# A change to a kernel

A Trainium2 kernel in raw Bass. Each change is traced through the code before it is run; then its result is given, and at the end why.

## The inputs

From the reference program:

~~~python
kernel_name = 'mk_seq_postln_d1_jaxref_r4_83cfb6'
~~~

The reference program's inputs, by name, type and shape:

~~~text
L0_attn_x: float32 [2, 4096, 256]
L0_attn_WA: float32 [16, 256]
L0_attn_WB: float32 [16, 256]
L0_attn_WC: float32 [256, 16]
L0_attn_WD: float32 [256, 256]
L0_attn_bD: float32 [256]
L0_attn_Wg: float32 [256, 256]
L0_attn_bg: float32 [256]
L0_ffn_attention_mask: float32 [4, 1, 1024, 1024]
L0_ffn_position_ids: int32 [4, 1024]
L0_ffn_router_w: float32 [256, 1]
L0_ffn_router_b: float32 [1]
L0_ffn_wq: float32 [256, 256]
L0_ffn_wk: float32 [256, 256]
L0_ffn_wv: float32 [256, 256]
L0_ffn_wo: float32 [256, 256]
L0_ffn_w1: float32 [256, 1024]
L0_ffn_w2: float32 [1024, 256]
L0_ffn_ln1: float32 [256]
L0_ffn_ln2: float32 [256]
~~~

## The kernel

This version passes the check below. Parts that the changes do not touch are left out, as marked.

~~~python
from contextlib import ExitStack
import numpy as np
import concourse.bass as bass
from concourse import mybir
ALU = mybir.AluOpType
ACT = mybir.ActivationFunctionType
F32 = mybir.dt.float32
BF16 = mybir.dt.bfloat16
I32 = mybir.dt.int32
X = mybir.AxisListType.X
P = 128
B, S, D = 2, 4096, 256
N = 16
F = 1024
H, HD = 16, 16
KD = D // P
T = 4
GT = T * P
NG = S // GT
U = 4
LOOPS = NG // U
BROW = 32
K = S // 8
MS = 1024
C = K // P
LN_EPS = 1e-5
RMS_EPS = 1e-6
ROPE_BASE = 10000.0
DIGIT = 4
CAND = 2 ** DIGIT - 1
ROUNDS = 32 // DIGIT
VALS = 6
SLOTS = 6
ER = SLOTS * HD
HG = 4
HP = 32
TURNS = H // HG
UNITS = C * HG
AHEAD = 4
S_BANKS = (0, 1, 6, 7)
LAG = 8
FB = F // P
SIGN = -2 ** 31
MAGIC = 1.5 * 2.0 ** 23
# ... lines 45 to 47 left out
PI_MAX = float(np.nextafter(np.float32(np.pi), np.float32(0)))
INV_FREQ = [float(v) for v in np.float32(1.0) / np.power(np.float32(ROPE_BASE), np.arange(0, HD, 2, dtype=np.float32) / np.float32(HD))]
def before(turn, u, j):
    return turn * (U // 2) + (u + 1 - j) // 2
class Steps:
    def __init__(self, eng, sem):
        self.eng, self.sem, self.base, self.k, self.reg, self.per = eng, sem, 0, 0, None, 0
# ... lines 55 to 57 left out
    def done(self, ins):
        self.k += 1
        ins.then_inc(self.sem, 1)
        return self.value()
    def link(self, ins):
        self.eng.wait_ge(self.sem, self.done(ins))
    def enter(self, reg, per):
        self.base, self.k, self.reg, self.per = self.base + self.k, 0, reg, per
    def leave(self, trips):
        assert self.k == self.per, (self.k, self.per)
        self.base, self.k, self.reg = self.base + trips * self.per, 0, None
def build(nc, x_in, WA, WB, WC, WD, bD, Wg, bg, mask_in, pos_in, router_w, router_b,
          wq, wk, wv, wo, w1, w2, ln1, ln2, out):
    with ExitStack() as ctx:
        def sb(name, shape, dt=F32):
            return ctx.enter_context(nc.sbuf_tensor(name, shape, dt))
        def sem(name):
            return ctx.enter_context(nc.semaphore(name))
        def sems(name, n=2):
            return [sem(f"{name}{i}") for i in range(n)]
        mt_dram = [nc.dram_tensor(f"mt_scratch{b}", (MS, K), F32, kind="Internal").ap() for b in range(B)]
        x1_dram = nc.dram_tensor("x1_scratch", (B * S, D), F32, kind="Internal").ap()
        ps = ctx.enter_context(nc.psum_tensor("ps", [P, 8, 512], F32))
# ... lines 81 to 97 left out
        arena = sb("arena", [P, (U + 4) * T * D])
# ... lines 99 to 101 left out
        arena2 = sb("arena2", [P, 9216])
# ... lines 103 to 113 left out
        W = sb("W", [P, B, NG, T])
        ident_b = sb("ident_b", [P, P], BF16)
# ... lines 116 to 158 left out
        w2_sb = sb("w2_sb", [P, FB, D])
# ... lines 160 to 168 left out
        m_k = [big[:, b * C * K:(b + 1) * C * K].rearrange("p (c k) -> p c k", c=C) for b in range(B)]
        prT = [big[:, n * 2048:(n + 1) * 2048].rearrange("p (h c n) -> p h c n", h=HG, c=C) for n in range(2)]
        hidden_sb = big[:, :].rearrange("p (f n) -> p f n", f=FB)
        big2 = sb("big2", [P, MS // P // 2, K])
        ms = [sb(f"ms{b}", [P, 6, C]) for b in range(B)]
        hn = wgdT[:, :, :].rearrange("p k (h d) -> p (k h) d", h=2)
        hnT = sb("hnT", [P, KD, K])
        qk = sb("qk", [P, C, 2 * D])
        onT = sb("onT", [P, H // HG, K])
        rope_a = onT[:, 0:2, :]
        rope_b = arena2[:, 1024:2048].rearrange("p (c n) -> p c n", c=2)
        v_sb = [sb(f"v_sb{b}", [P, C, D]) for b in range(B)]
        e_rest = arena2[:, 4096:5120].rearrange("p (e n) -> p e n", e=2)
        e_sb = [arena2[:, 5120 + e * 1536:6656 + e * 1536].bitcast(BF16).rearrange(
            "p (m h s k) -> p m h s k", m=2, h=H, s=SLOTS) for e in range(2)]
        qkT = [arena[:, 4096 * m:4096 * (m + 1)].bitcast(BF16)[0:ER, 0:H * K].rearrange("r (h n) -> r h n", h=H)
               for m in range(2)]
# ... lines 186 to 207 left out
        x_sel_in = sems("x_sel_in")
# ... lines 209 to 211 left out
        mT_ready = sems("mT_ready")
        mT_stored = sems("mT_stored")
# ... lines 214 to 216 left out
        ms_ready = sems("ms_ready")
        rms_ready = sems("rms_ready")
        hn_ready = sems("hn_ready")
        hnT_done = sems("hnT_done")
        hnT_ready = sems("hnT_ready")
# ... lines 222 to 227 left out
        trig_ready = sems("trig_ready")
        rope_ready = sems("rope_ready")
        e_parts = sem("e_parts")
        e_ready = sem("e_ready")
        eT_done = [sem(f"eT_done{n}") for n in range(4)]
        qT_ready = sem("qT_ready")
        kT_ready = sem("kT_ready")
# ... lines 235 to 248 left out
        w2_done = sems("w2_done")
        x2_ready = sems("x2_ready")
# ... lines 251 to 286 left out
        def hg_is(hg, n):
            return isinstance(hg, int) and hg == n
# ... lines 289 to 306 left out
        def _(sp):
            sp.dma_start(wraw[:, 0, :, :], Wg.rearrange("(h e) d -> e h d", e=P)).then_inc(w_loaded, 16)
            sp.dma_start(wraw[:, 1, :, :], WD.rearrange("(h e) d -> e h d", e=P)).then_inc(w_loaded, 16)
            sp.dma_start(wab_raw[:, 0, :], WA).then_inc(w_loaded, 16)
            sp.dma_start(wab_raw[:, 1, :], WB).then_inc(w_loaded, 16)
            sp.dma_start(wc_raw[:, :, :], WC.rearrange("(h e) n -> e h n", e=P)).then_inc(w_loaded, 16)
            for u in range(U):
                sp.dma_start(x_sb[u][:, :, :], xin_rows[u]).then_inc(x_loaded[u], 16)
            bgr, bDr = (v.rearrange("(a d) -> a d", a=1).broadcast_to((3, D)) for v in (bg, bD))
            sp.dma_start(bias_row[:, 0:D], bgr).then_inc(w_loaded, 16)
            sp.dma_start(bias_row[:, D:2 * D], bDr).then_inc(w_loaded, 16)
            sp.dma_start(rw_row[:, :], router_w.rearrange("d a -> a d").broadcast_to((P, D))).then_inc(w_loaded, 16)
            sp.dma_start(rb_col[:, :], router_b.rearrange("(a d) -> a d", a=1).broadcast_to((P, 1))).then_inc(w_loaded, 16)
            sp.dma_start(wqk[:, :, 0:D], wq.rearrange("(k p) n -> p k n", p=P)).then_inc(w2_loaded, 16)
            sp.dma_start(wqk[:, :, D:2 * D], wk.rearrange("(k p) n -> p k n", p=P)).then_inc(w2_loaded, 16)
            sp.dma_start(wv_sb[:, :, :], wv.rearrange("(k p) n -> p k n", p=P)).then_inc(w2_loaded, 16)
            sp.dma_start(w1_sb[:, :, :], w1.rearrange("(k p) f -> p k f", p=P)).then_inc(w2_loaded, 16)
            sp.dma_start(w2_sb[:, :, :], w2.rearrange("(f p) n -> p f n", p=P)).then_inc(w2_loaded, 16)
            with nc.allow_non_contiguous_dma("two short columns"):
                sp.dma_start(ln_col[:, 0, :], ln1.rearrange("(k p) -> p k", p=P)).then_inc(w2_loaded, 16)
                sp.dma_start(ln_col[:, 1, :], ln2.rearrange("(k p) -> p k", p=P)).then_inc(w2_loaded, 16)
            sp.wait_ge(zeroed, 1)
            wo_v = wo.rearrange("(g h e) n -> h e g n", h=HG, e=HD)
            for h in range(HG):
                sp.dma_start(wo_pad[h * HP:h * HP + HD, :, :], wo_v[h]).then_inc(w2_loaded, 16)
            for b in range(B):
                def body(i, more, b=b):
                    turn = i + b * LOOPS
                    for u in range(U):
                        j, G = u % 2, U * turn + u
                        if more:
                            sp.wait_ge(s_ready, (G + 1) * 2)
                            sp.wait_ge(xT_done[1], G + 1)
                            sp.dma_start(x_sb[u][:, :, :], xin_rows[G + U]).then_inc(x_loaded[u], 16)
                        sp.wait_ge(x1_ready, (G + 1) * T)
                        sp.dma_start(x1_rows[G], x1_sb[j][:, :, :]).then_inc(x1_stored[b][j], 16)
                        sp.wait_ge(ob_ready, (G + 1) * T)
                        sp.dma_start(out_rows[G], ob_sb[j][:, :, :]).then_inc(ob_stored[b][j], 16)
                if b < B - 1:
                    with sp.Fori(0, LOOPS) as i:
                        body(i, True)
                else:
                    with sp.Fori(0, LOOPS - 1) as i:
                        body(i, True)
                    body(LOOPS - 1, False)
            for b in range(B):
                for h in range(2):
                    sp.wait_ge(mT_ready[b], (h + 1) * MS // P // 2)
                    sp.dma_start(mt_dram[b].rearrange("(h n p) q -> h p n q", p=P, h=2)[h],
                                 big2[:, :, :]).then_inc(mT_stored[b], 16)
            for b in range(B):
                for j in range(2):
                    sp.wait_ge(ob_stored[b][j], 16 * NG // 2)
            sp.wait_ge(scattered, 16 * B * C)
        @block.gpsimd
        def _(pool):
# ... lines 363 to 412 left out
            def gather(dst, table, index, signal):
                pool.indirect_dma_start(out=dst, out_offset=None, in_=table,
                                        in_offset=bass.IndirectOffsetOnAxis(ap=index, axis=0)).then_inc(signal, 16)
            def rsqrt(dst, src, ready, n, signal):
                pool.wait_ge(ready, n)
                pool.tensor_tensor(dst, src, minus_half[:, 0:C], ALU.pow).then_inc(signal, 1)
            mask_rows = mask_in.rearrange("a o s t -> (a o s) t")
            pos_rows = pos_in.rearrange("a (s o) -> (a s) o", o=1)
# ... lines 421 to 424 left out
            for b in range(B):
                for c in range(C):
                    gather(x_sel[b][:, c, :], x1_dram, row_x[:, b, c:c + 1], x_sel_in[b])
                for c in range(C):
                    gather(m_rows[b][:, c, :], mask_rows, row_m[:, b, c:c + 1], m_rows_in[b])
                for c in range(C):
                    gather(pos_i[:, b, c:c + 1], pos_rows, row_m[:, b, c:c + 1], pos_in_s[b])
                rsqrt(ms[b][:, 2, :], ms[b][:, 1, :], ms_ready[b], 1, rms_ready[b])
            pool.wait_ge(mT_done[0], MS // P)
            for b in range(B):
                pool.wait_ge(mT_stored[b], 32)
                for c in range(C):
                    gather(m_k[b][:, c, :], mt_dram[b], row_t[:, b, c:c + 1], m_k_in[b])
            for b in range(B):
# ... lines 439 to 464 left out
        def _(pe):
# ... lines 466 to 550 left out
            def turn_mask_rows(b):
                pe.wait_ge(m_rows_in[b], 16 * C)
                for n in range(MS // P):
                    if n >= 2:
                        pe.wait_ge(mT_ready[b], n - 1)
                    elif b > 0:
                        pe.wait_ge(mT_ready[b - 1], MS // P)
                    for c in range(C):
                        mm = pe.transpose(ps[:, n % 2, c * P:(c + 1) * P], m_rows[b][:, c, n * P:(n + 1) * P], ident[:, :])
                    mm.then_inc(mT_done[b], 1)
            def turn_mask_columns(b):
                pe.wait_ge(m_k_in[b], 16 * C)
                pe.wait_ge(qT_ready, C * 2)
                for c in range(C):
                    if c >= 2:
                        pe.wait_ge(nm_ready[b], c - 1)
                    elif b > 0:
                        pe.wait_ge(nm_ready[b - 1], C)
                    for k in range(C):
                        mm = pe.transpose(ps[:, c % 2, k * P:(k + 1) * P], m_k[b][:, k, c * P:(c + 1) * P], ident[:, :])
                    mm.then_inc(nm_done[b], 1)
            def turn_hn(b, first):
                for k in range(KD):
                    for c in range(C):
                        pe.wait_ge(hn_ready[b], first + c + 1)
                        mm = pe.transpose(ps[:, 2 + k, c * P:(c + 1) * P], hn[:, c, k * P:(k + 1) * P], ident[:, :])
                    mm.then_inc(hnT_done[b], 1)
            def project(b):
                pe.wait_ge(hnT_ready[b], KD)
                for c in range(C):
                    if c >= 2:
                        pe.wait_ge(qk_ready[b], c - 1)
                        pe.wait_ge(v_ready[b], c - 1)
                    for k in range(KD):
                        mm = pe.matmul(ps[:, 4 + c % 2, :], hnT[:, k, c * P:(c + 1) * P], wqk[:, k, :],
                                       start=(k == 0), stop=(k == KD - 1))
                    mm.then_inc(qk_done[b], 1)
                    for k in range(KD):
                        mm = pe.matmul(ps[:, 6 + c % 2, 0:D], hnT[:, k, c * P:(c + 1) * P], wv_sb[:, k, :],
                                       start=(k == 0), stop=(k == KD - 1))
                    mm.then_inc(v_done[b], 1)
            psb = ps[:, :, :].bitcast(BF16)
            def turn_split(b):
                with pe.Fori(0, C // 2) as i:
                    for e in range(2):
                        done = 2 * i + e + b * C
                        pe.wait_ge(e_ready, (done + 1) * 2)
                        for m in range(2):
                            for half in range(2):
                                pe.wait_ge((qT_ready, kT_ready)[m], done * 2)
                                for h in range(8):
                                    mm = pe.transpose(psb[0:ER, 2 * m + half, h * P:(h + 1) * P],
                                                      e_sb[e][:, m, 8 * half + h, :, :], ident_b[:, :])
                                mm.then_inc(eT_done[2 * m + half], 1)
            def attention(b):
                pe.wait_ge(nm_ready[B - 1], C)
                pe.wait_ge(v_ready[B - 1], C)
                pe.wait_ge(qT_ready, (b + 1) * C * 2)
                pe.wait_ge(kT_ready, (b + 1) * C * 2)
                if b > 0:
                    pe.wait_ge(x2_ready[b - 1], C)
                pe.wait_ge(zeroed, 3)
                def scores(hg, u):
# ... lines 614 to 617 left out
                    pe.matmul(ps[:, S_BANKS[u % AHEAD], :], qkT[0][:, bass.ds(hg * HG + h, 1), c * P:(c + 1) * P],
                              qkT[1][:, bass.ds(hg * HG + h, 1), :], start=True, stop=True).then_inc(s_done, 1)
                def turn_probs(hg, u):
                    n = unit_number(b, hg, u)
# ... lines 622 to 627 left out
                    mm.then_inc(prT_done, 1)
                def values(hg, c, half):
                    turn = hg + b * TURNS
                    if half == 0:
                        for par in range(2):
                            pe.wait_ge(prT_copied[par], turn * (UNITS // 2) + 2 * (c + 1))
                        if c == 0:
                            pe.wait_ge(v_cur_ready, turn + 1)
                            if not first(b, hg):
                                pe.wait_ge(onT_ready, turn)
                    for k in range(half * C // 2, (half + 1) * C // 2):
                        for h in range(HG):
                            mm = pe.matmul(ps[h * HP:(h + 1) * HP, 4, c * P:(c + 1) * P],
                                           v_cur[:, k, h, :], prT[c % 2][:, h, k, :],
                                           start=(k == 0), stop=(k == C - 1))
                    if half == 1:
                        mm.then_inc(pv_done, 1)
                        pe.wait_ge(rinv_ready, turn * 2 * C + 2 * c + 2)
                        pe.transpose(ps[:, 5, c * P:(c + 1) * P], rinv_w[:, c, :, :], ident[:, :]).then_inc(rT_done, 1)
# ... lines 647 to 668 left out
            def project_out(b):
                pe.wait_ge(onT_ready, (b + 1) * TURNS)
                for c in range(C):
                    for g in range(H // HG):
                        mm = pe.matmul(ps[:, 6 + c // 2, (c % 2) * D:(c % 2 + 1) * D], onT[:, g, c * P:(c + 1) * P],
                                       wo_pad[:, g, :], start=(g == 0), stop=(g == H // HG - 1))
                    mm.then_inc(wo_done[b], 1)
            def feed_forward(b):
                pe.wait_ge(hnT_ready[b], 2 * KD)
                for f in range(FB):
                    if f >= 2:
                        pe.wait_ge(gelu_ready[b], f - 1)
                    for k in range(KD):
                        mm = pe.matmul(ps[:, 4 + f % 2, :], w1_sb[:, k, f * P:(f + 1) * P], hnT[:, k, :],
                                       start=(k == 0), stop=(k == KD - 1))
                    mm.then_inc(h1_done[b], 1)
                pe.wait_ge(gelu_ready[b], FB)
                for c in range(C):
                    for f in range(FB):
                        mm = pe.matmul(ps[:, 0 + c // 2, (c % 2) * D:(c % 2 + 1) * D], hidden_sb[:, f, c * P:(c + 1) * P],
                                       w2_sb[:, f, :], start=(f == 0), stop=(f == FB - 1))
                    mm.then_inc(w2_done[b], 1)
            turn_hn(0, 0)
            project(0)
            turn_mask_rows(0)
            turn_mask_rows(1)
            pe.wait_ge(mT_ready[1], MS // P)
            turn_split(0)
            turn_mask_columns(0)
            pe.wait_ge(kT_ready, C * 2)
            turn_hn(1, 0)
            project(1)
            turn_mask_columns(1)
            for b in range(B):
                attention(b)
                project_out(b)
                turn_hn(b, C)
                if b < B - 1:
                    pe.wait_ge(hnT_ready[b], 2 * KD)
                    turn_split(b + 1)
                    pe.wait_ge(qT_ready, (b + 2) * C * 2)
                feed_forward(b)
        @block.scalar
        def _(act):
            act.wait_ge(wt_done, 1)
            for c in range(KD):
                act.copy(wgdT[:, c, :], ps[:, c, :]).then_inc(wt_copied, 1)
            act.copy(wcT[:, :], ps[0:N, 3, 0:D]).then_inc(wt_copied, 1)
            for b in range(B):
                with act.Fori(0, LOOPS) as i:
                    turn = i + b * LOOPS
                    def copy_xT(u):
                        j, G = u % 2, U * turn + u
                        for c in range(KD):
                            act.wait_ge(xT_done[c], G + 1)
                            if c == 0:
                                act.wait_ge(gd_done, 2 * G - 2 if u else 2 * G)
                            act.copy(xT[j][:, c, :], ps[:, c, :]).then_inc(xT_copied[j], 1)
                    def recurrence(u):
                        j = u % 2
# ... lines 729 to 752 left out
            def copy_hnT(b, first):
                for k in range(KD):
                    act.wait_ge(hnT_done[b], first + k + 1)
                    act.copy(hnT[:, k, :], ps[:, 2 + k, :]).then_inc(hnT_ready[b], 1)
            def copy_qk(b):
                for c in range(C):
                    act.wait_ge(qk_done[b], c + 1)
                    if b > 0:
                        act.wait_ge(e_ready, 2 * C * b)
                    act.copy(qk[:, c, :], ps[:, 4 + c % 2, :]).then_inc(qk_ready[b], 1)
            def sines(b):
                act.wait_ge(angle_ready[b], 1)
                act.activation(trig[b][:, 4, :, :], trig[b][:, 3, :, :], ACT.Sin)
                act.activation(trig[b][:, 5, :, :], trig[b][:, 3, :, :], ACT.Sin, scale=0.5).then_inc(sin_ready[b], 1)
            def copy_mask_rows(b):
                for n in range(MS // P):
                    act.wait_ge(mT_done[b], n + 1)
                    if n == MS // P // 2:
                        act.wait_ge(mT_stored[b], 16)
                    elif b > 0 and n == 0:
                        act.wait_ge(mT_stored[b - 1], 32)
                    act.mul(big2[:, n % (MS // P // 2), :], ps[:, n % 2, :], -1.0).then_inc(mT_ready[b], 1)
            def split(b):
                with act.Fori(0, C // 2) as i:
                    for e in range(2):
                        done = 2 * i + e + b * C
                        q, k = e_sb[e][:, 0, :, :, :], e_sb[e][:, 1, :, :, :]
                        h2 = e_sb[e][:, :, :, 0:1, :].broadcast_to((P, 2, H, 2, HD))
                        act.wait_ge(e_parts, 2 * done + 1)
                        act.copy(q[:, :, 2:5:2, :], h2[:, 0])
                        act.copy(k[:, :, 1:6:4, :], h2[:, 1])
                        act.wait_ge(e_parts, 2 * done + 2)
                        act.copy(q[:, :, 1, :], q[:, :, 3, :])
                        act.copy(k[:, :, 2, :], k[:, :, 3, :]).then_inc(e_ready, 1)
                        for half in range(2):
                            act.wait_ge(eT_done[half], done + 1)
                            act.copy(qkT[0][:, 8 * half:8 * half + 8, bass.ds((2 * i + e) * P, P)],
                                     ps[:, :, :].bitcast(BF16)[0:ER, half, :].rearrange("r (h n) -> r h n", h=8)
                                     ).then_inc(qT_ready, 1)
            def attention(b):
                def exponentials(hg, u):
                    c, h = units[u]
                    n = unit_number(b, hg, u)
                    act.wait_ge(sm_ready, n + 1)
                    if not first(b, hg) or u >= 4:
                        act.wait_ge(prT_done, n - 3)
                    if h == 0 and not first(b, hg):
                        act.wait_ge(rinv_ready, (hg + b * TURNS) * 2 * C - 2 * C + 2 * c + 1)
                    act.activation(pr[u % 4][:, 0:K - 1], sm[u % 4][:, 0:K - 1], ACT.Exp,
                                   bias=nmax[:, c, h:h + 1], scale=-1.0,
                                   accum_out=rsum[:, c, h:h + 1]).then_inc(pr_ready, 1)
                def copy_heads(hg):
                    turn = hg + b * TURNS
                    act.wait_ge(pv_done, turn * C + C)
                    if not first(b, hg):
                        act.wait_ge(onT_ready, turn)
                    act.copy(oT[:, :], ps[:, 4, :]).then_inc(oT_ready, 1)
                def turn_body(hg):
                    for u in range(UNITS):
                        exponentials(hg, u)
                        if u == 6 and not hg_is(hg, 0):
                            copy_heads(hg - 1)
                        if u % 2 == 0 and u >= 2:
                            copy_probs(act, act.copy, b, hg, u - 2)
                        elif u == 0 and not hg_is(hg, 0):
                            copy_probs(act, act.copy, b, hg - 1, UNITS - 2)
                    if hg_is(hg, TURNS - 1):
                        copy_probs(act, act.copy, b, hg, UNITS - 2)
                        copy_heads(hg)
                all_turns(act, turn_body)
            def hidden(b):
                for f in range(FB):
                    act.wait_ge(h1_done[b], f + 1)
                    if b > 0 and f == 0:
                        act.wait_ge(w2_done[b - 1], C)
                    act.activation(hidden_sb[:, f, :], ps[:, 4 + f % 2, :], ACT.Gelu_apprx_tanh).then_inc(gelu_ready[b], 1)
            copy_hnT(0, 0)
            copy_qk(0)
# ... lines 831 to 837 left out
            for b in range(B):
                attention(b)
                copy_hnT(b, KD)
                if b < B - 1:
                    split(b + 1)
                hidden(b)
        @block.vector
        def _(dve):
            step = Steps(dve, dve_step)
# ... lines 847 to 1065 left out
            def mean_square(b, sums, out_):
                for c in range(C):
                    last = step.done(dve.tensor_tensor_reduce(
                        rope_a[:, c // 2, (c % 2) * D:(c % 2 + 1) * D], x_sel[b][:, c, :], x_sel[b][:, c, :], 1.0, 0.0, ALU.mult, ALU.add,
                        ms[b][:, sums, c:c + 1]))
                dve.wait_ge(dve_step, last)
                dve.tensor_scalar(ms[b][:, out_, :], ms[b][:, sums, :], 1.0 / D, RMS_EPS, ALU.mult,
                                  ALU.add).then_inc(ms_ready[b], 1)
            def normalised(b, col, n):
                dve.wait_ge(rms_ready[b], n)
                for c in range(C):
                    dve.tensor_scalar(hn[:, c, :], x_sel[b][:, c, :], ms[b][:, col, c:c + 1], None,
                                      ALU.mult).then_inc(hn_ready[b], 1)
            def angles(b):
                tr = trig[b]
                dve.wait_ge(pos_in_s[b], 16 * C)
                step.link(dve.tensor_copy(pos_f[:, b, :], pos_i[:, b, :]))
                step.link(dve.tensor_tensor(
                    tr[:, 0, :, :], pos_f[:, b, :].rearrange("p (c o) -> p c o", o=1).broadcast_to((P, C, HD // 2)),
                    inv_f[:, :].rearrange("p (o k) -> p o k", o=1).broadcast_to((P, C, HD // 2)), ALU.mult))
                step.link(dve.tensor_scalar(tr[:, 1], tr[:, 0], 1.0 / (2 * np.pi), MAGIC, ALU.mult, ALU.add))
                step.link(dve.tensor_scalar(tr[:, 2], tr[:, 1], MAGIC, None, ALU.subtract))
                step.link(dve.scalar_tensor_tensor(tr[:, 1], tr[:, 2], -PI2_A, tr[:, 0], ALU.mult, ALU.add))
                step.link(dve.scalar_tensor_tensor(tr[:, 0], tr[:, 2], -PI2_B, tr[:, 1], ALU.mult, ALU.add))
                step.link(dve.scalar_tensor_tensor(tr[:, 1], tr[:, 2], -PI2_C, tr[:, 0], ALU.mult, ALU.add))
                dve.tensor_scalar(tr[:, 3], tr[:, 1], PI_MAX, -PI_MAX, ALU.min, ALU.max).then_inc(angle_ready[b], 1)
            def values(b):
                for c in range(C):
                    dve.wait_ge(v_done[b], c + 1)
                    dve.tensor_copy(v_sb[b][:, c, :], ps[:, 6 + c % 2, 0:D]).then_inc(v_ready[b], 1)
            def rope(b):
                tr = trig[b]
                dve.wait_ge(sin_ready[b], 1)
                step.link(dve.tensor_tensor(tr[:, 6], tr[:, 5], tr[:, 5], ALU.mult))
                step.link(dve.tensor_scalar(tr[:, 7], tr[:, 6], -2.0, 1.0, ALU.mult, ALU.add))
                hs = lambda ap: ap.rearrange("p (h z k) -> p h z k", z=2, k=HD // 2)
                for c in range(C):
                    dve.wait_ge(qk_ready[b], c + 1)
                    cos = tr[:, 7, c:c + 1, :].rearrange("p (o z) k -> p o z k", z=1)
                    sin = tr[:, 4, c:c + 1, :]
                    a, r, q = hs(rope_a[:, c % 2, :]), hs(rope_b[:, c % 2, :]), hs(qk[:, c, :])
                    if c >= 2:
                        dve.wait_ge(rope_ready[b], c - 1)
                    dve.tensor_tensor(a, q, cos.broadcast_to((P, 2 * H, 2, HD // 2)), ALU.mult)
                    for z in range(2):
                        last = step.done(dve.tensor_tensor(r[:, :, z], q[:, :, 1 - z],
                                                           sin.broadcast_to((P, 2 * H, HD // 2)), ALU.mult))
                    dve.wait_ge(dve_step, last)
                    dve.tensor_tensor(q[:, :, 0], a[:, :, 0], r[:, :, 0], ALU.subtract)
                    dve.tensor_tensor(q[:, :, 1], a[:, :, 1], r[:, :, 1], ALU.add).then_inc(rope_ready[b], 1)
            def copy_mask(b):
                for c in range(C):
                    dve.wait_ge(nm_done[b], c + 1)
                    dve.tensor_copy(nmask[b][:, c, :], ps[:, c % 2, :]).then_inc(nm_ready[b], 1)
            def split(b):
                with dve.Fori(0, C // 2) as i:
                    step.enter(i, 2 * 2)
                    for e in range(2):
                        done = 2 * i + e + b * C
                        for n in range(4):
                            dve.wait_ge(eT_done[n], 2 * i + b * C)
                        src = qk[:, bass.ds(2 * i + e, 1), :].rearrange("p o (m h k) -> p (o m) h k", m=2, h=H)
                        es = e_sb[e]
                        rest = e_rest[:, e, :].rearrange("p (m h k) -> p m h k", m=2, h=H)
                        if e == 0:
                            dve.wait_ge(rope_ready[b], C)
                        dve.wait_ge(e_ready, 2 * (2 * i + b * C))
                        dve.tensor_copy(es[:, :, :, 0, :], src).then_inc(e_parts, 1)
                        dve.wait_ge(e_parts, 2 * done + 1)
                        step.link(dve.tensor_tensor(rest, src, es[:, :, :, 0, :], ALU.subtract))
                        dve.tensor_copy(es[:, :, :, 3, :], rest).then_inc(e_parts, 1)
                        dve.wait_ge(e_parts, 2 * done + 2)
                        step.done(dve.tensor_tensor(es[:, 0, :, 5, :], rest[:, 0], es[:, 0, :, 3, :], ALU.subtract))
                        dve.tensor_tensor(es[:, 1, :, 4, :], rest[:, 1], es[:, 1, :, 3, :],
                                          ALU.subtract).then_inc(e_ready, 1)
                        for half in range(2):
                            dve.wait_ge(eT_done[2 + half], done + 1)
                            dve.tensor_copy(qkT[1][:, 8 * half:8 * half + 8, bass.ds((2 * i + e) * P, P)],
                                            ps[:, :, :].bitcast(BF16)[0:ER, 2 + half, :].rearrange(
                                                "r (h n) -> r h n", h=8)).then_inc(kT_ready, 1)
                step.leave(C // 2)
            def attention(b):
                if b > 0:
                    dve.wait_ge(wo_done[b - 1], C)
                def masked(hg, u):
                    c, h = units[u]
                    n = unit_number(b, hg, u)
                    dve.wait_ge(s_done, n + 1)
                    if not first(b, hg) or u >= 4:
                        dve.wait_ge(pr_ready, n - 3)
                    dve.nop(nofuse=True)
                    dve.tensor_tensor_reduce(sm[u % 4][:, 0:K - 1], ps[:, S_BANKS[u % AHEAD], 0:K - 1],
                                             nmask[b][:, c, 0:K - 1], 1.0, 3.4e38, ALU.add, ALU.min,
                                             nmax[:, c, h:h + 1]).then_inc(sm_ready, 1)
                def inverses(hg, c):
                    turn = hg + b * TURNS
                    dve.wait_ge(pr_ready, turn * UNITS + HG * (c + 1))
                    dve.reciprocal(rinv[:, c, :], rsum[:, c, :]).then_inc(rinv_ready, 1)
                    if not first(b, hg):
                        dve.wait_ge(rT_done, turn * C - C + c + 1)
                    dve.wait_ge(rinv_ready, turn * 2 * C + 2 * c + 1)
                    dve.tensor_copy(rinv_w[:, c, :, :], rinv[:, c, :].rearrange("p (h o) -> p h o", o=1)
                                    .broadcast_to((P, HG, HP))).then_inc(rinv_ready, 1)
                def normalise_heads(hg):
                    turn = hg + b * TURNS
                    dve.wait_ge(rT_done, turn * C + C)
                    dve.wait_ge(oT_ready, turn + 1)
                    dve.tensor_tensor(onT[:, bass.ds(hg, 1), :].rearrange("p o n -> p (o n)"), oT[:, :], ps[:, 5, :],
                                      ALU.mult).then_inc(onT_ready, 1)
                def late(hg, u):
                    if (u - 3) % 2 and 0 <= u - 3 < UNITS:
                        copy_probs(dve, dve.tensor_copy, b, hg, u - 3)
                    if (u - 5) % HG == 0 and 0 <= (u - 5) // HG < C:
                        inverses(hg, (u - 5) // HG)
                    if u == UNITS + 7:
                        normalise_heads(hg)
                def turn_body(hg):
                    for u in range(UNITS):
                        masked(hg, u)
                        late(hg, u)
                        if not hg_is(hg, 0):
                            late(hg - 1, u + UNITS)
                    if hg_is(hg, TURNS - 1):
                        for u in range(UNITS, 2 * UNITS):
                            late(hg, u)
                all_turns(dve, turn_body)
# ... lines 1192 to 1197 left out
            def second_sum(b):
                for c in range(C):
                    dve.wait_ge(w2_done[b], c // 2 * 2 + 2)
                    dve.tensor_tensor(x_sel[b][:, c, :], x_sel[b][:, c, :],
                                      ps[:, c // 2, (c % 2) * D:(c % 2 + 1) * D], ALU.add).then_inc(x2_ready[b], 1)
            def finish(b):
                dve.wait_ge(x2_ready[b], C)
                for c in range(C):
                    last = step.done(dve.scalar_tensor_tensor(keep[b][:, c, :], x_sel[b][:, c, :], w_sel[:, b, c:c + 1],
                                                              keep[b][:, c, :], ALU.mult, ALU.add))
                dve.wait_ge(dve_step, last)
                for c in range(C):
                    last = step.done(dve.bn_stats(stat2[:, c, :], keep[b][:, c, :]))
                dve.wait_ge(dve_step, last)
                for c in range(C):
                    last = step.done(dve.bn_aggr(mv2[:, c, :], stat2[:, c, :]))
                dve.wait_ge(dve_step, last)
                dve.tensor_scalar(ms[b][:, 1, :], mv2[:, :, 1], LN_EPS, None, ALU.add).then_inc(ve2_ready[b], 1)
                dve.wait_ge(pow3_ready[b], 1)
                for c in range(C):
                    dve.tensor_scalar(x_sel[b][:, c, :], keep[b][:, c, :], mv2[:, c, 0:1], ms[b][:, 2, c:c + 1],
                                      ALU.subtract, ALU.mult).then_inc(fin_ready[b], 1)
            def kept(b):
                for bb in range(B):
                    dve.wait_ge(ob_stored[bb][b], 16 * NG // 2)
                for c in range(C):
                    last = step.done(dve.scalar_tensor_tensor(keep[b][:, c, :], x_sel[b][:, c, :], not_m[:, b, c:c + 1],
                                                              x_sel[b][:, c, :], ALU.mult, ALU.add))
            dve.wait_ge(x_sel_in[0], 16 * C)
            mean_square(0, 0, 1)
            kept(0)
            normalised(0, 2, 1)
            values(0)
            angles(0)
            rope(0)
            dve.wait_ge(rope_ready[0], C)
            dve.wait_ge(x_sel_in[1], 16 * C)
            mean_square(1, 0, 1)
            kept(1)
            split(0)
            dve.wait_ge(hnT_done[0], KD)
            normalised(1, 2, 1)
            copy_mask(0)
            values(1)
            angles(1)
            rope(1)
            copy_mask(1)
            for b in range(B):
                attention(b)
                residual(b)
                mean_square(b, 3, 4)
                normalised(b, 5, 2)
                if b < B - 1:
                    split(b + 1)
                    second_sum(b)
            finish(0)
            second_sum(1)
            finish(1)
_INS = ['L0_attn_x', 'L0_attn_WA', 'L0_attn_WB', 'L0_attn_WC', 'L0_attn_WD', 'L0_attn_bD', 'L0_attn_Wg', 'L0_attn_bg',
        'L0_ffn_attention_mask', 'L0_ffn_position_ids', 'L0_ffn_router_w', 'L0_ffn_router_b', 'L0_ffn_wq', 'L0_ffn_wk',
        'L0_ffn_wv', 'L0_ffn_wo', 'L0_ffn_w1', 'L0_ffn_w2', 'L0_ffn_ln1', 'L0_ffn_ln2']
def kernel(**inputs):
# ... lines 1260 to 1263 left out
    for name in _INS:
        a = np.ascontiguousarray(inputs[name])
        arrays[f"in_{name}"] = a
        args.append(nc.dram_tensor(f"in_{name}", a.shape, mybir.dt.from_np(a.dtype), kind="ExternalInput").ap())
    out = nc.dram_tensor("out", (B, S, D), F32, kind="ExternalOutput").ap()
# ... lines 1269 to 1272 left out
~~~

## The check

Each version is built for the chip and then run in the instruction-level simulator with its race detector on. The run must end, and the outputs must be finite and agree with the reference within bounds. A version can fail by a data race, a semaphore race, a deadlock, NaN or inf, wrong values, a read of memory that it has not written, or a refusal by the build. The simulator fills memory that was never written with NaN and refuses most reads of bytes that still belong to an earlier tile.

## Change 1, to the kernel above

~~~diff
--- before.py
+++ after.py
@@ -36,6 +36,7 @@
 HP = 32
 TURNS = H // HG
 UNITS = C * HG
+M_STORES = 4
 AHEAD = 4
 S_BANKS = (0, 1, 6, 7)
 LAG = 8
@@ -169,14 +170,13 @@
         m_k = [big[:, b * C * K:(b + 1) * C * K].rearrange("p (c k) -> p c k", c=C) for b in range(B)]
         prT = [big[:, n * 2048:(n + 1) * 2048].rearrange("p (h c n) -> p h c n", h=HG, c=C) for n in range(2)]
         hidden_sb = big[:, :].rearrange("p (f n) -> p f n", f=FB)
-        big2 = sb("big2", [P, MS // P // 2, K])
+        m_turned = [m[:, 4096:8192].rearrange("p (n q) -> p n q", n=MS // P) for m in (arena2, arena)]
         ms = [sb(f"ms{b}", [P, 6, C]) for b in range(B)]
         hn = wgdT[:, :, :].rearrange("p k (h d) -> p (k h) d", h=2)
         hnT = sb("hnT", [P, KD, K])
         qk = sb("qk", [P, C, 2 * D])
         onT = sb("onT", [P, H // HG, K])
-        rope_a = onT[:, 0:2, :]
-        rope_b = arena2[:, 1024:2048].rearrange("p (c n) -> p c n", c=2)
+        rope_a, rope_b = (sb(f"rope_{n}", [P, 2, 2 * D]) for n in "ab")
         v_sb = [sb(f"v_sb{b}", [P, C, D]) for b in range(B)]
         e_rest = arena2[:, 4096:5120].rearrange("p (e n) -> p e n", e=2)
         e_sb = [arena2[:, 5120 + e * 1536:6656 + e * 1536].bitcast(BF16).rearrange(
@@ -350,10 +350,11 @@
                         body(i, True)
                     body(LOOPS - 1, False)
             for b in range(B):
-                for h in range(2):
-                    sp.wait_ge(mT_ready[b], (h + 1) * MS // P // 2)
-                    sp.dma_start(mt_dram[b].rearrange("(h n p) q -> h p n q", p=P, h=2)[h],
-                                 big2[:, :, :]).then_inc(mT_stored[b], 16)
+                for h in range(M_STORES):
+                    per = MS // P // M_STORES
+                    sp.wait_ge(mT_ready[b], (h + 1) * per)
+                    sp.dma_start(mt_dram[b].rearrange("(h n p) q -> h p n q", p=P, h=M_STORES)[h],
+                                 m_turned[b][:, h * per:(h + 1) * per, :]).then_inc(mT_stored[b], 16)
             for b in range(B):
                 for j in range(2):
                     sp.wait_ge(ob_stored[b][j], 16 * NG // 2)
@@ -425,14 +426,17 @@
             for b in range(B):
                 for c in range(C):
                     gather(x_sel[b][:, c, :], x1_dram, row_x[:, b, c:c + 1], x_sel_in[b])
+                if b > 0:
+                    rsqrt(ms[0][:, 2, :], ms[0][:, 1, :], ms_ready[0], 1, rms_ready[0])
                 for c in range(C):
                     gather(m_rows[b][:, c, :], mask_rows, row_m[:, b, c:c + 1], m_rows_in[b])
+            rsqrt(ms[1][:, 2, :], ms[1][:, 1, :], ms_ready[1], 1, rms_ready[1])
+            for b in range(B):
                 for c in range(C):
                     gather(pos_i[:, b, c:c + 1], pos_rows, row_m[:, b, c:c + 1], pos_in_s[b])
-                rsqrt(ms[b][:, 2, :], ms[b][:, 1, :], ms_ready[b], 1, rms_ready[b])
             pool.wait_ge(mT_done[0], MS // P)
             for b in range(B):
-                pool.wait_ge(mT_stored[b], 32)
+                pool.wait_ge(mT_stored[b], 16 * M_STORES)
                 for c in range(C):
                     gather(m_k[b][:, c, :], mt_dram[b], row_t[:, b, c:c + 1], m_k_in[b])
             for b in range(B):
@@ -590,18 +594,16 @@
                                        start=(k == 0), stop=(k == KD - 1))
                     mm.then_inc(v_done[b], 1)
             psb = ps[:, :, :].bitcast(BF16)
-            def turn_split(b):
-                with pe.Fori(0, C // 2) as i:
-                    for e in range(2):
-                        done = 2 * i + e + b * C
-                        pe.wait_ge(e_ready, (done + 1) * 2)
-                        for m in range(2):
-                            for half in range(2):
-                                pe.wait_ge((qT_ready, kT_ready)[m], done * 2)
-                                for h in range(8):
-                                    mm = pe.transpose(psb[0:ER, 2 * m + half, h * P:(h + 1) * P],
-                                                      e_sb[e][:, m, 8 * half + h, :, :], ident_b[:, :])
-                                mm.then_inc(eT_done[2 * m + half], 1)
+            def turn_split(b, c):
+                done = c + b * C
+                pe.wait_ge(e_ready, (done + 1) * 2)
+                for m in range(2):
+                    for half in range(2):
+                        pe.wait_ge((qT_ready, kT_ready)[m], done * 2)
+                        for h in range(8):
+                            mm = pe.transpose(psb[0:ER, 2 * m + half, h * P:(h + 1) * P],
+                                              e_sb[c % 2][:, m, 8 * half + h, :, :], ident_b[:, :])
+                        mm.then_inc(eT_done[2 * m + half], 1)
             def attention(b):
                 pe.wait_ge(nm_ready[B - 1], C)
                 pe.wait_ge(v_ready[B - 1], C)
@@ -673,7 +675,7 @@
                         mm = pe.matmul(ps[:, 6 + c // 2, (c % 2) * D:(c % 2 + 1) * D], onT[:, g, c * P:(c + 1) * P],
                                        wo_pad[:, g, :], start=(g == 0), stop=(g == H // HG - 1))
                     mm.then_inc(wo_done[b], 1)
-            def feed_forward(b):
+            def hidden(b):
                 pe.wait_ge(hnT_ready[b], 2 * KD)
                 for f in range(FB):
                     if f >= 2:
@@ -682,18 +684,19 @@
                         mm = pe.matmul(ps[:, 4 + f % 2, :], w1_sb[:, k, f * P:(f + 1) * P], hnT[:, k, :],
                                        start=(k == 0), stop=(k == KD - 1))
                     mm.then_inc(h1_done[b], 1)
+            def second_product(b, c):
                 pe.wait_ge(gelu_ready[b], FB)
-                for c in range(C):
-                    for f in range(FB):
-                        mm = pe.matmul(ps[:, 0 + c // 2, (c % 2) * D:(c % 2 + 1) * D], hidden_sb[:, f, c * P:(c + 1) * P],
-                                       w2_sb[:, f, :], start=(f == 0), stop=(f == FB - 1))
-                    mm.then_inc(w2_done[b], 1)
+                for f in range(FB):
+                    mm = pe.matmul(ps[:, 6 + c // 2, (c % 2) * D:(c % 2 + 1) * D], hidden_sb[:, f, c * P:(c + 1) * P],
+                                   w2_sb[:, f, :], start=(f == 0), stop=(f == FB - 1))
+                mm.then_inc(w2_done[b], 1)
             turn_hn(0, 0)
             project(0)
             turn_mask_rows(0)
             turn_mask_rows(1)
             pe.wait_ge(mT_ready[1], MS // P)
-            turn_split(0)
+            for c in range(C):
+                turn_split(0, c)
             turn_mask_columns(0)
             pe.wait_ge(kT_ready, C * 2)
             turn_hn(1, 0)
@@ -703,11 +706,11 @@
                 attention(b)
                 project_out(b)
                 turn_hn(b, C)
-                if b < B - 1:
-                    pe.wait_ge(hnT_ready[b], 2 * KD)
-                    turn_split(b + 1)
-                    pe.wait_ge(qT_ready, (b + 2) * C * 2)
-                feed_forward(b)
+                hidden(b)
+                for c in range(C):
+                    if b < B - 1:
+                        turn_split(b + 1, c)
+                    second_product(b, c)
         @block.scalar
         def _(act):
             act.wait_ge(wt_done, 1)
@@ -767,28 +770,27 @@
             def copy_mask_rows(b):
                 for n in range(MS // P):
                     act.wait_ge(mT_done[b], n + 1)
-                    if n == MS // P // 2:
-                        act.wait_ge(mT_stored[b], 16)
-                    elif b > 0 and n == 0:
-                        act.wait_ge(mT_stored[b - 1], 32)
-                    act.mul(big2[:, n % (MS // P // 2), :], ps[:, n % 2, :], -1.0).then_inc(mT_ready[b], 1)
+                    act.mul(m_turned[b][:, n, :], ps[:, n % 2, :], -1.0).then_inc(mT_ready[b], 1)
             def split(b):
-                with act.Fori(0, C // 2) as i:
-                    for e in range(2):
-                        done = 2 * i + e + b * C
-                        q, k = e_sb[e][:, 0, :, :, :], e_sb[e][:, 1, :, :, :]
-                        h2 = e_sb[e][:, :, :, 0:1, :].broadcast_to((P, 2, H, 2, HD))
-                        act.wait_ge(e_parts, 2 * done + 1)
-                        act.copy(q[:, :, 2:5:2, :], h2[:, 0])
-                        act.copy(k[:, :, 1:6:4, :], h2[:, 1])
-                        act.wait_ge(e_parts, 2 * done + 2)
-                        act.copy(q[:, :, 1, :], q[:, :, 3, :])
-                        act.copy(k[:, :, 2, :], k[:, :, 3, :]).then_inc(e_ready, 1)
-                        for half in range(2):
-                            act.wait_ge(eT_done[half], done + 1)
-                            act.copy(qkT[0][:, 8 * half:8 * half + 8, bass.ds((2 * i + e) * P, P)],
-                                     ps[:, :, :].bitcast(BF16)[0:ER, half, :].rearrange("r (h n) -> r h n", h=8)
-                                     ).then_inc(qT_ready, 1)
+                def copy_turned(c):
+                    for half in range(2):
+                        act.wait_ge(eT_done[half], c + b * C + 1)
+                        act.copy(qkT[0][:, 8 * half:8 * half + 8, c * P:(c + 1) * P],
+                                 ps[:, :, :].bitcast(BF16)[0:ER, half, :].rearrange("r (h n) -> r h n", h=8)
+                                 ).then_inc(qT_ready, 1)
+                for c in range(C):
+                    done = c + b * C
+                    q, k = e_sb[c % 2][:, 0, :, :, :], e_sb[c % 2][:, 1, :, :, :]
+                    h2 = e_sb[c % 2][:, :, :, 0:1, :].broadcast_to((P, 2, H, 2, HD))
+                    act.wait_ge(e_parts, 2 * done + 1)
+                    act.copy(q[:, :, 2:5:2, :], h2[:, 0])
+                    act.copy(k[:, :, 1:6:4, :], h2[:, 1])
+                    act.wait_ge(e_parts, 2 * done + 2)
+                    act.copy(q[:, :, 1, :], q[:, :, 3, :])
+                    act.copy(k[:, :, 2, :], k[:, :, 3, :]).then_inc(e_ready, 1)
+                    if c:
+                        copy_turned(c - 1)
+                copy_turned(C - 1)
             def attention(b):
                 def exponentials(hg, u):
                     c, h = units[u]
@@ -1118,32 +1120,32 @@
                     dve.wait_ge(nm_done[b], c + 1)
                     dve.tensor_copy(nmask[b][:, c, :], ps[:, c % 2, :]).then_inc(nm_ready[b], 1)
             def split(b):
-                with dve.Fori(0, C // 2) as i:
-                    step.enter(i, 2 * 2)
-                    for e in range(2):
-                        done = 2 * i + e + b * C
-                        for n in range(4):
-                            dve.wait_ge(eT_done[n], 2 * i + b * C)
-                        src = qk[:, bass.ds(2 * i + e, 1), :].rearrange("p o (m h k) -> p (o m) h k", m=2, h=H)
-                        es = e_sb[e]
-                        rest = e_rest[:, e, :].rearrange("p (m h k) -> p m h k", m=2, h=H)
-                        if e == 0:
-                            dve.wait_ge(rope_ready[b], C)
-                        dve.wait_ge(e_ready, 2 * (2 * i + b * C))
-                        dve.tensor_copy(es[:, :, :, 0, :], src).then_inc(e_parts, 1)
-                        dve.wait_ge(e_parts, 2 * done + 1)
-                        step.link(dve.tensor_tensor(rest, src, es[:, :, :, 0, :], ALU.subtract))
-                        dve.tensor_copy(es[:, :, :, 3, :], rest).then_inc(e_parts, 1)
-                        dve.wait_ge(e_parts, 2 * done + 2)
-                        step.done(dve.tensor_tensor(es[:, 0, :, 5, :], rest[:, 0], es[:, 0, :, 3, :], ALU.subtract))
-                        dve.tensor_tensor(es[:, 1, :, 4, :], rest[:, 1], es[:, 1, :, 3, :],
-                                          ALU.subtract).then_inc(e_ready, 1)
-                        for half in range(2):
-                            dve.wait_ge(eT_done[2 + half], done + 1)
-                            dve.tensor_copy(qkT[1][:, 8 * half:8 * half + 8, bass.ds((2 * i + e) * P, P)],
-                                            ps[:, :, :].bitcast(BF16)[0:ER, 2 + half, :].rearrange(
-                                                "r (h n) -> r h n", h=8)).then_inc(kT_ready, 1)
-                step.leave(C // 2)
+                def copy_turned(c):
+                    for half in range(2):
+                        dve.wait_ge(eT_done[2 + half], c + b * C + 1)
+                        dve.tensor_copy(qkT[1][:, 8 * half:8 * half + 8, c * P:(c + 1) * P],
+                                        ps[:, :, :].bitcast(BF16)[0:ER, 2 + half, :].rearrange(
+                                            "r (h n) -> r h n", h=8)).then_inc(kT_ready, 1)
+                dve.wait_ge(rope_ready[b], C)
+                for c in range(C):
+                    done = c + b * C
+                    for n in range(4):
+                        if done >= 2:
+                            dve.wait_ge(eT_done[n], done - 1)
+                    src = qk[:, c:c + 1, :].rearrange("p o (m h k) -> p (o m) h k", m=2, h=H)
+                    es = e_sb[c % 2]
+                    rest = e_rest[:, c % 2, :].rearrange("p (m h k) -> p m h k", m=2, h=H)
+                    dve.tensor_copy(es[:, :, :, 0, :], src).then_inc(e_parts, 1)
+                    dve.wait_ge(e_parts, 2 * done + 1)
+                    step.link(dve.tensor_tensor(rest, src, es[:, :, :, 0, :], ALU.subtract))
+                    dve.tensor_copy(es[:, :, :, 3, :], rest).then_inc(e_parts, 1)
+                    dve.wait_ge(e_parts, 2 * done + 2)
+                    step.done(dve.tensor_tensor(es[:, 0, :, 5, :], rest[:, 0], es[:, 0, :, 3, :], ALU.subtract))
+                    dve.tensor_tensor(es[:, 1, :, 4, :], rest[:, 1], es[:, 1, :, 3, :],
+                                      ALU.subtract).then_inc(e_ready, 1)
+                    if c:
+                        copy_turned(c - 1)
+                copy_turned(C - 1)
             def attention(b):
                 if b > 0:
                     dve.wait_ge(wo_done[b - 1], C)
@@ -1199,7 +1201,7 @@
                 for c in range(C):
                     dve.wait_ge(w2_done[b], c // 2 * 2 + 2)
                     dve.tensor_tensor(x_sel[b][:, c, :], x_sel[b][:, c, :],
-                                      ps[:, c // 2, (c % 2) * D:(c % 2 + 1) * D], ALU.add).then_inc(x2_ready[b], 1)
+                                      ps[:, 6 + c // 2, (c % 2) * D:(c % 2 + 1) * D], ALU.add).then_inc(x2_ready[b], 1)
             def finish(b):
                 dve.wait_ge(x2_ready[b], C)
                 for c in range(C):
@@ -1223,24 +1225,23 @@
                 for c in range(C):
                     last = step.done(dve.scalar_tensor_tensor(keep[b][:, c, :], x_sel[b][:, c, :], not_m[:, b, c:c + 1],
                                                               x_sel[b][:, c, :], ALU.mult, ALU.add))
-            dve.wait_ge(x_sel_in[0], 16 * C)
-            mean_square(0, 0, 1)
-            kept(0)
-            normalised(0, 2, 1)
+            for b in range(B):
+                dve.wait_ge(x_sel_in[b], 16 * C)
+                mean_square(b, 0, 1)
+                if b > 0:
+                    dve.wait_ge(hnT_done[b - 1], KD)
+                normalised(b, 2, 1)
             values(0)
             angles(0)
             rope(0)
-            dve.wait_ge(rope_ready[0], C)
-            dve.wait_ge(x_sel_in[1], 16 * C)
-            mean_square(1, 0, 1)
-            kept(1)
+            for b in range(B):
+                dve.wait_ge(mT_stored[b], 16 * M_STORES)
             split(0)
-            dve.wait_ge(hnT_done[0], KD)
-            normalised(1, 2, 1)
+            for b in range(B):
+                kept(b)
             copy_mask(0)
             values(1)
             angles(1)
-            rope(1)
             copy_mask(1)
             for b in range(B):
                 attention(b)
@@ -1248,10 +1249,10 @@
                 mean_square(b, 3, 4)
                 normalised(b, 5, 2)
                 if b < B - 1:
+                    rope(b + 1)
                     split(b + 1)
-                    second_sum(b)
+                second_sum(b)
             finish(0)
-            second_sum(1)
             finish(1)
 _INS = ['L0_attn_x', 'L0_attn_WA', 'L0_attn_WB', 'L0_attn_WC', 'L0_attn_WD', 'L0_attn_bD', 'L0_attn_Wg', 'L0_attn_bg',
         'L0_ffn_attention_mask', 'L0_ffn_position_ids', 'L0_ffn_router_w', 'L0_ffn_router_b', 'L0_ffn_wq', 'L0_ffn_wk',
~~~

### Trace

1. Hunks in order.
   - `M_STORES = 4` is added.
   - `big2` goes. `m_turned` becomes views of `arena2[4096:8192]` and `arena[4096:8192]`. `rope_a` and `rope_b` get memory of their own.
   - SP stores each turned mask in four DMAs.
   - Pool moves the `rsqrt` calls and position gathers, and waits `mT_stored` at 64.
   - PE: `turn_split` takes one `c`. `feed_forward` becomes `hidden` and `second_product`, whose output moves to banks 6 and 7. The main loop is reordered.
   - ACT: `copy_mask_rows` loses its waits, and `split` is unrolled with a delayed `copy_turned`. The ACT main loop has no hunk.
   - DVE: `split` gets the same form, `second_sum` reads banks 6 and 7, and `kept`, `normalised`, `rope(1)` and `second_sum` move.

2. Shapes of the turned masks. MS // P = 8 and K = 512, so a mask takes 8 * 512 = 4096 floats. `arena` has 8 * 4 * 256 = 8192 columns and `arena2` has 9216, so both slices fit. In SP, `per` is 2; h = 0 waits for 2 and stores blocks 0 and 1, and h = 3 waits for 8 and stores 6 and 7. Four DMAs add 64, which equals `16 * M_STORES`. The stored row order (h n p) is the old one. `rope_a` and `rope_b` add 2 * 4096 bytes while `big2` gave back 8192 bytes, so the space is unchanged.

3. Does a split overwrite a mask whose store is still reading it? `m_turned[0]` overlaps `e_rest` and `e_sb`; `m_turned[1]` overlaps `qkT[1]`. DVE now runs `dve.wait_ge(mT_stored[b], 16 * M_STORES)` for both b before `split(0)`. ACT writes `e_sb` only after `e_parts`, which DVE raises later. The full count means the data has landed, so this closes.

4. What held the upper half of `arena` before? The definitions of `x_sb`, `x1_sb` and `ob_sb` are in left-out lines, although `arena` is sized for U + 4 row groups. The wait on `ob_stored` sits in `kept`, which now follows `split(0)`, and ACT writes `m_turned[1]` earlier with no printed wait on it. Whether `ob_sb` lies there, and whether Pool lines 421 to 424 wait on those stores, is not printed. A possible data race stays open.

5. Early DVE order. `normalised(1, 2, 1)` waits `hnT_done[0]` at KD. PE raises that in `turn_hn(0, 0)`, which needs only `hn_ready[0]` at 4, reached by `normalised(0, 2, 1)`. `rms_ready[1]` comes after Pool's row gathers, and those need no printed DVE progress. `values(0)` runs later; PE's `project(0)` merely waits at c = 2 for `v_ready[0]`. No cycle here.

6. Can PE's wait on `e_ready` be met by the wrong increments? The wait is `(done + 1) * 2`, which is 2 for c = 0. ACT and DVE each give one per c. In the old code DVE waited `eT_done[2 + half]` at done + 1 before starting the next c, so it could not run ahead. Now for c = 1, `done >= 2` is false and `copy_turned(0)` comes after the second `e_ready` increment. Its `e_parts` waits, 3 and 4, are met by its own increments. DVE alone can therefore bring `e_ready` to 2 while ACT's copies into `e_sb[0]` are unfinished. PE would read slots 1, 2 and 4 of q or 1, 2 and 5 of k too early. At c = 2 DVE needs `eT_done` at 1 only, so 3 from DVE plus 1 from ACT meets PE's wait for 4. This is a real unordered pair, but it depends on ACT lagging DVE by most of one chunk. On a level schedule ACT's short copies come first.

7. Liveness of `split(0)`. PE's `turn_split(0, 0)` needs `e_ready` at 2 and copies at 0. ACT and DVE do c = 1, then `copy_turned(0)` on `eT_done` at 1. PE at c = 1 needs `qT_ready` and `kT_ready` at 2, which those copies give. The last `copy_turned(3)` needs `eT_done` at 4, from `turn_split(0, 3)`. This split ends. `copy_qk(1)` waits `e_ready` at 8, which it reaches, and `qk` for batch 1 then stays until the moved `rope(1)`.

8. The reordered tail for b = 0. PE now runs `attention(0)`, `project_out(0)`, `turn_hn(0, C)`, `hidden(0)`, and only then `turn_split(1, 0)`. `hidden` has `if f >= 2: pe.wait_ge(gelu_ready[b], f - 1)`. For f = 0 and 1 it issues and raises `h1_done[0]` to 2. At f = 2 it waits for `gelu_ready[0]` at 1.

9. Who raises `gelu_ready[0]`? Only ACT's `hidden(0)`. ACT's loop, untouched by the diff, is `attention(b)`, `copy_hnT(b, KD)`, `if b < B - 1: split(b + 1)`, `hidden(b)`. So ACT enters `split(1)` first. There c = 0 has done = 4: it waits `e_parts` at 9 and 10 and raises `e_ready`. c = 1 has done = 5: it waits 11 and 12, raises `e_ready`, then calls `copy_turned(0)`, which waits `eT_done[0]` at 0 + 1 * 4 + 1 = 5.

10. Can `eT_done[0]` reach 5? `split(0)` left it at 4. The fifth increment comes only from PE's `turn_split(1, 0)`, behind all of `hidden(0)`. PE is held at f = 2 on ACT, and ACT is held in `copy_turned(0)` on PE. The old code avoided this by running `turn_split(b + 1)` before `feed_forward(b)`. Could DVE break the cycle? It runs `rope(1)` and `split(1)` and also stops in `copy_turned(0)` on `eT_done[2]` at 5. It raises neither semaphore. The cycle is closed on every schedule.

11. Banks in the remaining tail. `second_product` writes 6 and 7, and `turn_split` uses 0 to 3, so their interleaving does not collide. `project_out` used 6 and 7, and the residual reading them is left out; PE's wait for `hnT_ready` at 2 * KD follows through the normalised rows. With b = 1, `hidden` has no split in front of it on ACT and would not block, but execution does not get there.

12. Weighing. The count on `e_ready` can be met by DVE's two increments earlier in the run, and the reuse of `arena` is open; both depend on schedule or on unseen lines. The cycle between PE's wait for `gelu_ready[0]` and ACT's wait for `eT_done[0]` is certain and needs no timing. The expected failure is a deadlock in the feed-forward of batch 0, with a semaphore race report on `e_ready` as the nearest alternative.

Verdict before the run: it deadlocks (chance of passing: 2 in 100).

### Result

The version failed with a semaphore race.

~~~text
SemaphoreRace: DVE (I-5905) increments semaphore 158:e_ready from 2 to 3 and is not ordered after PE (I-1374)'s wait for it >= 2, which can be met by Activation (I-4029) (incremented it to 2) and also by this update: on hardware the wait may pass after either.
~~~

## Trying a fix

Step 6 found this: DVE's I-5905 is its c = 1 increment of e_ready, 2 to 3, unordered against PE's wait for 2, met by Activation's I-4029. DVE must first wait for 2 * done. Steps 8 to 10's deadlock needs ACT's hidden before split.

~~~diff
--- before.py
+++ after.py
@@ -841,7 +841,7 @@
                 attention(b)
                 copy_hnT(b, KD)
+                hidden(b)
                 if b < B - 1:
                     split(b + 1)
-                hidden(b)
         @block.vector
         def _(dve):
@@ -1133,4 +1133,5 @@
                         if done >= 2:
                             dve.wait_ge(eT_done[n], done - 1)
+                    dve.wait_ge(e_ready, 2 * done)
                     src = qk[:, c:c + 1, :].rearrange("p o (m h k) -> p (o m) h k", m=2, h=H)
                     es = e_sb[c % 2]
~~~

Each DVE chunk now starts after both e_ready increments of the chunk before, and ACT's next increment follows DVE's e_parts, so no later increment can stand in for a missing one. ACT's c = 0 increment waits on nothing DVE does afterwards, so no new cycle appears. ACT then serves hidden(0) before split(1), in PE's order. The remaining risk is a hidden conflict in left-out arena views or moved waits; a pass is likely. Chance of passing: 80 in 100.

The patched version passed the check.

The pass confirms the two hunks together; neither was tested alone, and the patched version was not run on a chip. The new wait is a cure: no increment by DVE can replace one that ACT still owes. It gives up DVE's freedom to begin a chunk while ACT finishes the one before. The same wait just before DVE's `e_ready` instruction would have held less. The rest of the change stays.

## Why change 1 failed

An increment that a wait for at least a count did not count, and that could stand in for one it counted, must be ordered after that wait or after the increments it counted. The earlier kernel ran `dve.wait_ge(eT_done[2 + half], done + 1)` before the next chunk. Change 1 puts that wait in `copy_turned(c - 1)`, behind DVE's `e_ready` increment for chunk c, so for c = 1 that increment is ordered after neither. A chip could be harmed (not run): by the Trainium skill's page "Trainium Architecture — The Big Picture", engines synchronize only through semaphores, and PE's `qT_ready` wait for chunk 0 is for 0.

The trace in hindsight. Step 6 found the reported pair, but step 12 ranked it below the deadlock as depending on the schedule. Step 6 had weakened it with "On a level schedule ACT's short copies come first". The message reports just such an arrival: the checker objects to missing order, not to a bad arrival. `split(0)` also comes before `attention(0)`, so its waits are met long before the feed-forward cycle.

Step 6 counts its c = 2 case correctly but leaves out a guard. After a count of 4 made of three DVE increments and one ACT increment, PE still waits for `qT_ready` at 2, which ACT raises in `copy_turned(0)` after its second `e_ready` increment. So `e_sb[1]` is not read early. Only a batch's first chunk lacks that guard.

Step 1 says that `copy_mask_rows` loses its waits; it loses those on `mT_stored` and keeps the one on `mT_done`. Step 5 says that Pool's row gathers need no printed DVE progress. Those of `m_rows[1]` stand behind Pool's `rsqrt` of `ms[0]`, which waits for `ms_ready[0]`. DVE raises it in `mean_square(0, 0, 1)` after waiting for `x_sel_in[0]`, whose gathers Pool issues earlier, so this adds no cycle. The question of step 4 rests on left-out lines; the patched run reported no race there, but the printed code does not show what orders those accesses.

The cycle of steps 8 to 10 recounts correctly, but the run of change 1 stopped before it. The patched version removes it, since ACT now calls `hidden(b)` before `split(b + 1)`, in PE's order.

To carry over. When a wait on a consumer is moved or delayed, check whether one of the engines incrementing a shared count can now supply another's share. Rank such an unordered increment by where it first occurs in the program, even if the likely timing looks harmless.
